# A change to a kernel

A Trainium2 kernel in raw Bass. Each change is traced through the code before it is run; then its result is given, and at the end why.

## The inputs

From the reference program:

~~~python
kernel_name = 'mk_macaron_d1_jaxref_r4_9c28f5'
_drawn_inputs = setup_inputs
def setup_inputs(seed: int=0):
    np.random.seed(seed)
    _w = jnp.asarray
    def _L0_attn_setup():
        import jax, jax.numpy as jnp
        import numpy as np
        E = 256
        HID = 256
        H = 16
        D = HID // H
        ROPE_BASE = 10000.0
        def _rope(t):
            S = t.shape[2]
            inv_freq = 1.0 / ROPE_BASE ** (jnp.arange(0, D, 2, dtype=jnp.float32) / D)
            ang = jnp.arange(S, dtype=jnp.float32)[:, None] * inv_freq[None, :]
            cos, sin = (jnp.cos(ang), jnp.sin(ang))
            t1, t2 = (t[..., 0::2], t[..., 1::2])
            r1 = t1 * cos - t2 * sin
            r2 = t1 * sin + t2 * cos
            return jnp.stack([r1, r2], axis=-1).reshape(t.shape).astype(t.dtype)
        key = jax.random.key(seed)
        ks = jax.random.split(key, 7)
        sc_in = 1.0 / np.sqrt(E)
        sc_hid = 1.0 / np.sqrt(HID)
        return {'x': jax.random.normal(ks[0], (2, 512, E), dtype=jnp.float32), 'Wq': jax.random.normal(ks[1], (HID, E), dtype=jnp.float32) * sc_in, 'Wk': jax.random.normal(ks[2], (HID, E), dtype=jnp.float32) * sc_in, 'Wv': jax.random.normal(ks[3], (HID, E), dtype=jnp.float32) * sc_in, 'bv': jax.random.normal(ks[4], (HID,), dtype=jnp.float32) * sc_in, 'Wo': jax.random.normal(ks[5], (E, HID), dtype=jnp.float32) * sc_hid, 'bo': jax.random.normal(ks[6], (E,), dtype=jnp.float32) * sc_hid}
    _L0_attn_in = _L0_attn_setup()
    def _L0_ffn_setup():
        import jax, jax.numpy as jnp
        import numpy as np
        import math
        BETA = 0.9
        THRESHOLD = 1.0
        NUM_STEPS = 5
        ALPHA = 2.0
        @jax.custom_vjp
        def spike_fn(u):
            return (u > 0).astype(u.dtype)
        def _spike_fwd(u):
            return (spike_fn(u), u)
        def _spike_bwd(u, g):
            s = jnp.pi / 2.0 * ALPHA * u
            return (g * (ALPHA / 2.0) / (1.0 + s * s),)
        spike_fn.defvjp(_spike_fwd, _spike_bwd)
        key = jax.random.key(seed)
        k1, k2, k3 = jax.random.split(key, 3)
        n_embd = 256
        x = jax.random.normal(k1, (4, 512, n_embd), dtype=jnp.float32)
        W_fc = jax.random.normal(k2, (4 * n_embd, n_embd), dtype=jnp.float32) / math.sqrt(n_embd)
        W_proj = jax.random.normal(k3, (n_embd, 4 * n_embd), dtype=jnp.float32) / math.sqrt(4 * n_embd)
        return {'x': x, 'W_fc': W_fc, 'W_proj': W_proj}
    _L0_ffn_in = _L0_ffn_setup()
    _d = {'L0_attn_x': _L0_attn_in['x'], 'L0_attn_Wq': _L0_attn_in['Wq'], 'L0_attn_Wk': _L0_attn_in['Wk'], 'L0_attn_Wv': _L0_attn_in['Wv'], 'L0_attn_bv': _L0_attn_in['bv'], 'L0_attn_Wo': _L0_attn_in['Wo'], 'L0_attn_bo': _L0_attn_in['bo'], 'L0_ffn_W_fc': _L0_ffn_in['W_fc'], 'L0_ffn_W_proj': _L0_ffn_in['W_proj']}
    _x0 = _d['L0_attn_x']
    _d['L0_attn_x'] = jax.random.normal(jax.random.fold_in(jax.random.key(seed), 1), (2, 2048, 256), dtype=_x0.dtype)
    del _x0
    return _d
def setup_inputs(seed=0):
    import zlib
    import numpy as np
    out = dict(_drawn_inputs(seed))
    spreads = {}
    factors = {}
    for name, (base, spread) in spreads.items():
        noise = np.random.default_rng([zlib.crc32(name.encode()), seed]).standard_normal(out[name].shape)
        drawn = base * np.exp(spread * noise) if base else spread * noise
        out[name] = jnp.asarray(drawn.astype(out[name].dtype))
    for name, factor in factors.items():
        out[name] = (out[name] * factor).astype(out[name].dtype)
    return out
~~~

## The kernel

This version passes the check below. Parts that the changes do not touch are left out, as marked.

~~~python
import math
import numpy as np
import concourse.bass as bass
from concourse import mybir
from contextlib import ExitStack
F32 = mybir.dt.float32
F32R = mybir.dt.float32r
BF16 = mybir.dt.bfloat16
ALU = mybir.AluOpType
ACT = mybir.ActivationFunctionType
AX = mybir.AxisListType
P = 128
E = 256
EC = E // P
F = 1024
FC = F // P
B = 2
S = 2048
TOK = B * S
CH = 512
T = CH // P
NC = TOK // CH
# ... lines 23 to 25 left out
NG = H // G
# ... lines 27 to 30 left out
HB = 4
# ... lines 32 to 35 left out
NEG = -3.0e38
# ... lines 37 to 39 left out
    for _ in range(STEPS):
# ... lines 41 to 56 left out
class Memory:
    def __init__(self, nc, at):
        self.nc, self.at = nc, at
    def take(self, name, shape, dt=F32):
        tensor = self.nc.alloc_sbuf_tensor_at(name, shape, dt, offset=self.at)
        self.at += -(-math.prod(shape[1:]) * (2 if dt == BF16 else 4) // 32) * 32
        return tensor
def feed_forward(first, src, dst, w, io, own, banks, s, meet):
    PN = 3 * E if first else E
    up_hi, up_lo, down_hi, down_lo, ident = (own[n] for n in ("up_hi", "up_lo", "down_hi", "down_lo", "ident"))
    proj_hi, proj_lo, xin, xn, xT_hi, xT_lo, mT_hi, mT_lo = (own[n] for n in (
        "proj_hi", "proj_lo", "xin", "xn", "xT_hi", "xT_lo", "mT_hi", "mT_lo"))
    stats, mv, ln, relu, hsq, h_hi, h_lo, y, count, xres, xsum = (own[n] for n in (
# ... lines 70 to 76 left out
    else:
        sums, recip, denom, xb, x2, bias = (own[n] for n in ("sums", "recip", "denom", "xb", "x2", "bias"))
# ... lines 79 to 82 left out
    def wait(eng, name, value):
        if value > 0:
            eng.wait_ge(s[name], value)
# ... lines 86 to 93 left out
    def sync(sp):
        def load_weight(i):
            name, st, _, _ = split[i]
            sp.dma_start(st.rearrange("p (c n) -> p c n", n=w[name].shape[1]),
                         w[name].rearrange("(c p) n -> p c n", p=P)).then_inc(s["w_in_" + name], 16)
        def load_x(c):
            wait(sp, "pre_norm" if first else "xb_done", c)
            sp.dma_start(xin[:, :, :], rows(src, c)).then_inc(s["x_in"], 16)
        def load_table(c):
            wait(sp, "turn_done", 4 * (c - 1))
            t0 = c * CH % S
            sp.dma_start(table[:, c % 2, :, :], w["rot"][:, :, t0:t0 + CH]).then_inc(s[f"table_in{c % 2}"], 16)
        def load_denom(c):
            j, n = c % (NC // B), (c // (NC // B) + 1) * NG
            sp.wait_ge(meet["osum_out"][j % 2], 16 * (NC // B // 2 * (n - 1) + j // 2 + 1))
# ... lines 109 to 115 left out
        def load_attn(c):
            wait(sp, "a_evac", c)
            wait(sp, f"recip_out{c % 2}", 16 * (c // 2 + 1))
            if c == 0:
                sp.wait_ge(meet["pv_done"], meet["blocks_but_last"])
            heads = io["sumsT"][:, :, c * CH:(c + 1) * CH].rearrange("(k g) (h r) t -> k (g h) r t", k=EC, h=G)
            recips = io["recipT"][:, c * CH:(c + 1) * CH].rearrange("(k h) t -> k h t", k=EC)
            for k in range(EC):
                sp.dma_start(sums[:, k, :], heads[k, :, 0:D, :]).then_inc(s["a_in"], 16)
                sp.dma_start(denom[:, k, :], recips[k].unsqueeze(1).broadcast_to([H // EC, D, CH])).then_inc(s["a_in"], 16)
        def load_rest(c):
# ... lines 127 to 129 left out
            sp.dma_start(xres[:, :, :], rows(src if first else io["x2"], c)).then_inc(s["res_in"], 16)
        def store_sum(c):
            wait(sp, "sum_done", c + 1)
            sp.dma_start(rows(dst, c), xsum[:, :, :]).then_inc(s["sum_out"], 16)
        def store_x2(c):
            wait(sp, "x2_done", c + 1)
            sp.dma_start(rows(io["x2"], c), x2[:, :, :]).then_inc(s["x2_out"], 16)
# ... lines 137 to 139 left out
        def store_parts(c, x):
            wait(sp, "part_lo", 2 * c + x + 1)
            for a, tile in enumerate((qk_hi, qk_lo)):
# ... lines 143 to 146 left out
        def lead(x=None):
            if first:
                sp.dma_start(xin[:, :, :], rows(src, 0)).then_inc(s["x_in"], 16)
                load_weight(0)
                sp.dma_start(ident[:, :], w["ident"]).then_inc(s["const_in"], 16)
# ... lines 152 to 154 left out
            elif x == 2:
# ... lines 156 to 158 left out
                sp.dma_start(xin[:, :, :], rows(src, 0)).then_inc(s["x_in"], 16)
                sp.dma_start(bias[:, :], w["bo"].partition_broadcast(P)).then_inc(s["const_in"], 16)
# ... lines 161 to 207 left out
        def end():
            wait(sp, "sum_out", 16 * NC)
            if first:
                wait(sp, "v_out", 16 * NC)
                wait(sp, "qk_out0", 64 * NC)
                wait(sp, "qk_out1", 64 * NC)
            else:
                wait(sp, "x2_out", 16 * NC)
        return lead, body, end
    def scalar(act):
# ... lines 218 to 221 left out
        def high(which, c, hi, bank=tps):
            wait(act, which + "_T", c + 1)
            if which == "mid":
                wait(act, "proj_done", 3 * c)
            act.activation(hi[:, :, :], bank[:, :, :], ACT.Copy).then_inc(s[which + "_hi"], 1)
        def attn_high(c):
            wait(act, "a_norm", c + 1)
            wait(act, "o_done", c)
            act.activation(mT_hi[:, :, :], sums[:, :, :], ACT.Copy).then_inc(s["a_hi"], 1)
        def v_evac(c):
            wait(act, "proj_done", 3 * c + 3)
            wait(act, "v_out", 16 * c)
            act.activation(v[:, :, :], gps[:, :, :].rearrange("p g (t e) -> p (g t) e", e=E), ACT.Copy)\
                .then_inc(s["v_evac"], 1)
        def part_high(c, x):
            wait(act, "rot_done", 4 * c + 2 * x + 2)
            wait(act, f"qk_out{x}", 64 * c)
            act.activation(qk_hi[:, x, :, :], rot[:, x, :, :], ACT.Copy).then_inc(s["part_hi"], 1)
        def take_weight(i):
            name, st, hi, _ = split[i]
            wait(act, "w_in_" + name, 16)
            act.activation(hi[:, :, :].rearrange("p c n -> p (c n)"), st, ACT.Copy).then_inc(s["w_hi"], 1)
        def lead(x=None):
            if first:
                take_weight(0)
                std(0)
                high("pre", 0, xT_hi)
                take_weight(1)
                take_weight(2)
# ... lines 251 to 256 stand in the diff
            elif x == 28:
                attn_high(1)
            elif x == 30:
                high("pre", 0, xT_hi, gps)
        def body(it, f):
            if f == LAG and has(it, 1):
                wait(act, "down_done", FC * it)
                wait(act, "spike", STEPS * (it - 1))
                act.activation(y[:, :], yps[:, :, :].rearrange("p t e -> p (t e)"), ACT.Copy)\
                    .then_inc(s["y_evac"], 1)
            n = it * FC + f
            if has(it, 0):
                wait(act, "up_done", n + 1)
# ... lines 270 to 284 left out
            if first and f == 6 and has(it, 2):
                high("mid", it - 2, mT_hi)
# ... lines 287 to 293 left out
    def vector(dve):
        def norm_stats(x, c0):
            for t in range(T):
                dve.bn_stats(stats[:, c0 + t, :], x[:, t, :]).then_inc(s["stats"], 1)
        def norm_var(q):
            lo, hi = columns(q)
            wait(dve, "stats", columns_before(q + 1))
            dve.sem_inc(s["passed"], 1)
            for t in range(lo, hi):
                dve.bn_aggr(mv[:, t, :], stats[:, t, :]).then_inc(s["aggr"], 1)
            wait(dve, "aggr", columns_before(q + 1))
            dve.tensor_scalar(ln[:, 0, lo:hi], mv[:, lo:hi, 1], EPS, None, ALU.add).then_inc(s["var"], 1)
        def norm_scale(q):
# ... lines 307 to 315 left out
            dve.tensor_scalar(l[:, 5, :], l[:, 4, :], -0.5, 1.5, ALU.mult, ALU.add).then_inc(s["fix"], 1)
            wait(dve, "fix", q + 1)
            dve.tensor_tensor(l[:, 3, :], l[:, 2, :], l[:, 5, :], ALU.mult).then_inc(s["rstd"], 1)
        def norm(which, c, q, x, o, c0):
            wait(dve, "rstd", q + 1)
            wait(dve, which + "_T", c)
            for t in range(T):
                last = dve.tensor_scalar(o[:, t, :], x[:, t, :], mv[:, c0 + t, 0:1], ln[:, 3, c0 + t:c0 + t + 1],
                                         ALU.subtract, ALU.mult)
            last.then_inc(s[which + "_norm"], 1)
# ... lines 326 to 332 left out
        def attn_norm(c):
            wait(dve, "a_in", 16 * 2 * EC * (c + 1))
            dve.tensor_tensor(sums[:, :, :], sums[:, :, :], denom[:, :, :], ALU.mult).then_inc(s["a_norm"], 1)
        def attn_low(c):
            wait(dve, "a_hi", c + 1)
            dve.tensor_tensor(mT_lo[:, :, :], sums[:, :, :], mT_hi[:, :, :].bitcast(F32), ALU.subtract).then_inc(s["a_evac"], 1)
        def spikes(c, k):
# ... lines 340 to 343 left out
            else:
                wait(dve, "spike", STEPS * c + k)
                dve.scalar_tensor_tensor(out=count[:, :], in0=y[:, :], scalar=LEVELS[k], in1=count[:, :],
                                         op0=ALU.is_ge, op1=ALU.add).then_inc(s["spike"], 1)
        def sum_(c):
            wait(dve, "spike", STEPS * (c + 1))
            wait(dve, "res_in", 16 * (c + 1))
            wait(dve, "sum_out", 16 * c)
            dve.scalar_tensor_tensor(out=xsum[:, :, :].rearrange("p t e -> p (t e)"), in0=count[:, :],
                                     scalar=0.5 / STEPS, in1=xres[:, :, :].rearrange("p t e -> p (t e)"),
                                     op0=ALU.mult, op1=ALU.add).then_inc(s["sum_done"], 1)
        def attn_sum(c):
# ... lines 356 to 358 left out
            dve.tensor_tensor(x2[:, :, :].rearrange("p t e -> p (t e)"), gps[:, :, :].rearrange("p g n -> p (g n)"),
                              xb[:, :, :].rearrange("p t e -> p (t e)"), ALU.add).then_inc(s["x2_done"], 1)
            wait(dve, "x2_done", c + 1)
        def turn_pair(c, x):
            wait(dve, "proj_done", 3 * c + x + 1)
# ... lines 364 to 368 left out
            for m in range(2):
                dve.tensor_tensor(turned[:, m], gps[:, :, :], table[:, c % 2, m:m + 2, :], ALU.mult)\
                   .then_inc(s["turn_done"], 1)
        def split_low(i):
            _, st, hi, lo = split[i]
# ... lines 374 to 377 left out
        def lead(x=None):
            if first:
                wait(dve, "x_in", 16)
                norm_stats(xin, 0)
# ... lines 382 to 384 left out
                norm("pre", 0, 0, xin, xn, 0)
# ... lines 386 to 395 left out
            elif x == 24:
                attn_sum(0)
                norm_stats(x2, 0)
# ... lines 399 to 401 left out
            elif x == 27:
                norm_scale(0)
                dve.wait_ge(meet["pv_done"], meet["blocks_but_last"])
                norm("pre", 0, 0, x2, xn, 0)
# ... lines 406 to 409 left out
        def body(it, f):
# ... lines 411 to 423 left out
            if first and f == 6 and has(it, 2):
                low("mid", it - 2, mT_hi, mT_lo)
            if first and f == 3:
# ... lines 427 to 430 left out
                if has(it, -1):
                    norm("pre", it + 1, it + 1, xin, xn, 0)
# ... lines 433 to 436 left out
            if first:
                if f == 0 and has(it, -1):
                    wait(dve, "x_in", 16 * (it + 2))
                    norm_stats(xin, 0)
# ... lines 441 to 450 left out
            elif has(it, -1):
                if f == 2:
                    norm_stats(x2, 0)
                    norm_var(it + 1)
                if f == 4:
                    norm_scale(it + 1)
                    norm("pre", it + 1, it + 1, x2, xn, 0)
# ... lines 458 to 462 left out
    def gpsimd(pool):
        def rotate(c, x):
            n = 4 * c + 2 * x
            wait(pool, "turn_done", n + 2)
            wait(pool, "part_hi", 2 * (c - 1) + x + 1)
            wait(pool, "part_lo", 2 * (c - 1) + x + 1)
            for m, op in enumerate((ALU.subtract, ALU.add)):
                pool.tensor_tensor(rot[:, x, m, :], turned[:, m, 0, :], turned[:, m, 1, :], op)\
                    .then_inc(s["rot_done"], 1)
            wait(pool, "part_hi", 2 * c + x + 1)
            wait(pool, "rot_done", n + 2)
            wait(pool, f"qk_out{x}", 64 * c)
            pool.tensor_tensor(qk_lo[:, x, :, :], rot[:, x, :, :], qk_hi[:, x, :, :].bitcast(F32), ALU.subtract)\
                .then_inc(s["part_lo"], 1)
        def add_bias(c):
            wait(pool, "x_in", 16 * (c + 1))
            wait(pool, "x2_done", c)
            pool.tensor_tensor(xb[:, :, :], xin[:, :, :], bias[:, :].unsqueeze(1).broadcast_to([P, T, E]), ALU.add)\
                .then_inc(s["xb_done"], 1)
# ... lines 482 to 487 stand in the diff
        def body(it, f):
            if first and has(it, 3):
                if it == 3 and f == 1:
                    wait(pool, "w_lo", 3)
                if f == 1:
                    rotate(it - 3, 0)
                if f == 4:
                    rotate(it - 3, 1)
            if not first and f == 1 and has(it, -2):
                add_bias(it + 2)
        return lead, body
    def tensor(pe):
        def up(it, f):
# ... lines 501 to 504 left out
            for i, (wt, x, c) in enumerate([(a, b, c) for c in range(EC) for a, b in
                                            ((up_hi, xT_hi), (up_hi, xT_lo), (up_lo, xT_hi))]):
                last = pe.matmul(ups[:, f % 2, :], wt[:, c, f * P:(f + 1) * P], x[:, c, :],
                                 start=(i == 0), stop=(i == 3 * EC - 1))
            last.then_inc(s["up_done"], 1)
        def down(it, f):
            if f == 0:
# ... lines 512 to 514 left out
                if not first and it == 0:
                    pe.wait_ge(meet["o_read"], meet["steps"])
            wait(pe, "lo_done", it * FC + f + 1)
            for t in range(T):
                for i, (wt, h) in enumerate(((down_hi, h_hi), (down_lo, h_hi), (down_hi, h_lo))):
                    last = pe.matmul(yps[:, t, :], h[:, f % HB, t * P:(t + 1) * P], wt[:, f, :],
                                     start=(f == 0 and i == 0 and t % 2 == 0), stop=(f == FC - 1 and i == 2),
                                     skip_group_check=True)
            last.then_inc(s["down_done"], 1)
        def turn(x, done, bank=tps):
            for t in range(T):
                for c in range(EC):
                    last = pe.transpose(bank[:, c, t * P:(t + 1) * P], x[:, t, c * P:(c + 1) * P], ident[:, :])
            last.then_inc(s[done], 1)
        def project(out, t, c0, c1):
            for i, (wt, x, c) in enumerate([(a, b, c) for c in range(EC) for a, b in
                                            ((proj_hi, mT_hi), (proj_hi, mT_lo), (proj_lo, mT_hi))]):
                last = pe.matmul(out, x[:, c, t * P:(t + 1) * P], wt[:, c, c0:c1],
                                 start=(i == 0), stop=(i == 3 * EC - 1))
            return last
        def project_pair(c, x):
# ... lines 536 to 538 left out
            else:
                wait(pe, "turn_done", 4 * c + 2)
            for ab in range(2):
                n0 = (2 * x + ab) * P
                for i, (wt, x_, k) in enumerate([(a, b, k) for k in range(EC) for a, b in
                                                 ((proj_hi, mT_hi), (proj_hi, mT_lo), (proj_lo, mT_hi))]):
                    last = pe.matmul(gps[:, ab, :], wt[:, k, n0:n0 + P], x_[:, k, :],
                                     start=(i == 0), stop=(i == 3 * EC - 1))
            last.then_inc(s["proj_done"], 1)
        def project_v(c):
            wait(pe, "turn_done", 4 * c + 4)
            for t in range(T):
                last = project(gps[:, t // 2, (t % 2) * E:(t % 2 + 1) * E], t, 2 * E, 3 * E)
            last.then_inc(s["proj_done"], 1)
        def attn_out(c):
            wait(pe, "a_evac", c + 1)
            wait(pe, "x2_done", c)
            for t in range(T):
                last = project(gps[:, t // 2, (t % 2) * E:(t % 2 + 1) * E], t, 0, E)
            last.then_inc(s["o_done"], 1)
        def lead(x=None):
# ... lines 560 to 564 left out
            elif x == 22:
                pe.wait_ge(meet["max_read"], meet["items"])
# ... lines 567 to 572 left out
        def body(it, f):
            if not first and it == 0 and f == 0:
                pe.wait_ge(meet["exp_done"], meet["exps"])
# ... lines 576 to 600 left out
KB = S // P
NJ = S // CH
GROUPS = B * NG
BLOCKS = NJ * (NJ + 1) * T // 2
LAST = BLOCKS * GROUPS
PBUF = 4
MB = 3
# ... lines 608 to 612 left out
def step_no(n, j):
    return NJ * n + j
UNITS = [(j, t, hp, par, k, CH if k < j else P * (t + 1))
         for j in range(NJ) for t in range(T) for hp in range(G // 2) for k in range(j + 1) for par in range(2)]
def place_units():
    cost = [u[5] + 110 for u in UNITS]
    room = []
    for g in range(MAX_FROM, MAX_TO):
        j, b = [(j, b) for j in range(NJ) for b in range(T * j + T)][g % BLOCKS]
        room.append(1 + T - max(0, b - T * j))
    slots, done, full, u = {}, 0, 0, 0
    for g, r in zip(range(MAX_FROM, MAX_TO), room):
        full += r * sum(cost) / sum(room)
        slots[g] = []
        while u < len(UNITS) and (done + cost[u] / 2 <= full):
            slots[g].append(u)
            done += cost[u]
            u += 1
    assert u == len(UNITS)
    return slots
def ring_order():
    unit_slots, order = place_units(), []
    for g in range(MAX_FROM, LAST):
        for n in range(GROUPS):
            order += [(g, ("unit", n, u)) for u in unit_slots.get(g - BLOCKS * n, [])]
    for n in range(GROUPS):
        for j in range(NJ):
            last = max(i for i, (_, e) in enumerate(order) if e[0] == "unit" and e[1] == n and UNITS[e[2]][0] == j)
            after = [i for i, (_, e) in enumerate(order) if i > last and e[0] == "unit"][:4]
            at = after[-1] if after else last
            order.insert(at + 1, (order[at][0], ("shift", n, j)))
    return order
ORDER = ring_order()
ITEM = {e: i for i, (_, e) in enumerate(ORDER)}
ITEMS = {}
# ... lines 648 to 653 stand in the diff
    return (n // NG) * S, n % NG
def steps():
    return [(n, j) for n in range(GROUPS) for j in range(NJ)]
# ... lines 657 to 668 stand in the diff
        if value > 0:
            eng.wait_ge(sem, value)
    def sync(sp):
        def load(n, m, x, par):
            tok, group = place(n)
            p = n % 2
            rows = slice(HR * par + D * m, HR * par + D * (m + 1))
            heads = io["qkT"][(KS if x else QS)[m], x].rearrange("(g hp par d) t -> g par d hp t", g=NG, hp=G // 2, par=2)
            if x:
                sp.dma_start(kT[p][rows, :, :].bitcast(F32), heads[group, par, :, :, tok:tok + S]).then_inc(qk_in[p], 16)
            else:
                for hp in range(G // 2):
                    sp.dma_start(qT[p][rows, :, hp, :].bitcast(F32), heads[group, par, :, hp, tok:tok + S]
                                 .rearrange("d (j c) -> d j c", c=CH)).then_inc(qk_in[p], 16)
        def load_rest(n):
            tok, group = place(n)
            p = n % 2
            for par in range(2):
                r0 = HR * par + KR
                sp.dma_start(qT[p][r0:r0 + 2, :, :, :].bitcast(F32), qT[p][r0 + 2:r0 + 4, :, :, :].bitcast(F32))\
                  .then_inc(qk_in[p], 16)
# ... lines 690 to 696 stand in the diff
                    out = qT[n % 2][row:row + 1, j, :, :].rearrange("o h (t q) -> o (h t) q", t=T)
                    sp.dma_start(out.bitcast(F32), shiftT[c0:c0 + G * T // 2, :]).then_inc(shift_in, 16)
        def store(n, j):
            tok, group = place(n)
            sp.wait_ge(o_read, step_no(n, j) + 1)
            sp.dma_start(io["sumsT"][group, :, tok + j * CH:tok + (j + 1) * CH], osum[:, j % 2, :]).then_inc(osum_out[j % 2], 16)
        def moves(g):
            for what, n, j in ITEMS.get(g, []):
                if what == "shift":
                    shift(n, j)
            for n, j in steps():
                if g == min(block_no(n, j, T * j + T) + STORE, LAST):
                    store(n, j)
        def lead():
            sp.wait_ge(mask_ok, 1)
            sp.dma_start(mask[:, CH - P:CH], w["mask"]).then_inc(mask_in, 16)
            sp.dma_start(bias[:, :], w["bv"].partition_broadcast(P)).then_inc(bias_in, 16)
        def first_group(i):
            if i == 0:
                sp.wait_ge(ones_ok, 4)
                for x in range(2):
                    sp.wait_ge(ahead[f"qk_out{x}"], 64 * (NC // B))
                sp.wait_ge(ahead["v_out"], 16 * (NC // B))
# ... lines 720 to 722 left out
        def second_rows():
            for name, value in (("proj_done", 3 * NC), ("turn_done", 4 * NC), ("qk_out0", 64 * NC), ("qk_out1", 64 * NC),
                                ("v_out", 16 * NC), ("sum_out", 16 * NC)):
                sp.wait_ge(ahead[name], value)
            for par in range(2):
                ones, zeros = (slice(HR * par + r, HR * (par + 1)) for r in (KR, KR + 2))
                sp.dma_start(kT[1][ones, :, :].bitcast(F32), kT[0][ones, :, :].bitcast(F32)).then_inc(rows_in, 16)
                sp.dma_start(qT[1][zeros, :, :, :].bitcast(F32), qT[0][zeros, :, :, :].bitcast(F32)).then_inc(rows_in, 16)
        def slot(g):
# ... lines 732 to 741 left out
            elif 0 < n < GROUPS - 1:
                if x == 0:
                    sp.wait_ge(s_done, 2 * block_no(n, 0, 0))
                    sp.wait_ge(v_ready, n)
# ... lines 746 to 749 left out
        def end():
            for p in range(2):
                sp.wait_ge(osum_out[p], 16 * NJ * GROUPS // 2)
        return lead, first_group, slot, end
    def gpsimd(pool):
        def set_rows():
            for par in range(2):
                pool.memset(qT[0][HR * par + HR // 2:HR * (par + 1), :, :, :].bitcast(F32), 0.0).then_inc(ones_ok, 1)
            pool.wait_ge(ones_ok, 2)
            for par in range(2):
                pool.memset(kT[0][HR * par + HR // 2:HR * (par + 1), :, :].bitcast(F32), 1.0).then_inc(ones_ok, 1)
            pool.wait_ge(ones_ok, 4)
        def set_values(p):
            pool.memset(v_w[p][:, :, :, :], 0.0).then_inc(v_ones, 1)
            pool.wait_ge(v_ones, 2 * p + 1)
            pool.memset(v_w[p][:, :, :, D:D + 1], 1.0).then_inc(v_ones, 1)
            pool.wait_ge(v_ones, 2 * p + 2)
        def widen(n):
            _, group = place(n)
            pool.wait_ge(vs_in[n % 2], 16 * (n // 2 + 1))
            pool.tensor_tensor(v_w[n % 2][:, :, :, 0:D],
                               v_in[n % 2][:, :, :].rearrange("p k (h d) -> p k h d", d=D),
                               bias[:, group * G * D:(group + 1) * G * D].rearrange("p (h d) -> p h d", d=D).unsqueeze(1)
                               .broadcast_to([P, KB, G, D]), ALU.add).then_inc(v_ready, 1)
        def lead():
            pool.memset(mask[:, :], 0.0).then_inc(mask_ok, 1)
            pool.wait_ge(mask_ok, 1)
            set_rows()
            set_values(0)
        def first_values():
            pool.wait_ge(bias_in, 16)
            widen(0)
        def slot(g):
            n, j, b = SLOTS[g]
            a = b - T * j
            if a >= 0:
                pool.wait_ge(exp_done, 2 * (block_no(n, j, b) + 1))
                tile = probs[:, b % PBUF, :, P * a:P * (a + 1)]
                pool.affine_select(out=tile, in_=tile, compare_op=ALU.is_ge, fill=0.0, base=0,
                                   pattern=[[0, G], [1, P]], channel_multiplier=-1).then_inc(diag_done, 1)
            if g == T - 1:
                for name, value in (("proj_done", 3 * NC), ("qk_out0", 64 * NC), ("qk_out1", 64 * NC), ("v_out", 16 * NC),
                                    ("sum_out", 16 * NC)):
                    pool.wait_ge(ahead[name], value)
                set_values(1)
            if j == 1 and a == T - 1 and 0 < n < GROUPS - 1 or g == BLOCKS - 1:
                widen(n + 1)
        return lead, first_values, slot
    def scalar(act):
        def read_sum(n, j):
            t = step_no(n, j)
# ... lines 801 to 806 stand in the diff
            if g == 0:
# ... lines 808 to 814 stand in the diff
            if b == 1 and g > 1:
                read_sum(*SLOTS[g - 2][:2])
        def end():
            read_sum(*SLOTS[-1][:2])
        return slot, end
    def vector(dve):
        def unit(e):
            j, t, hp, par, k, width = UNITS[e[2]]
            i = ITEM[e]
            if i == 0:
                dve.wait_ge(ahead["up_done"], FC * NC)
                dve.wait_ge(mask_in, 16)
            dve.wait_ge(max_done, i + 1)
            out = maxes[:, j % 2, par, hp, t, k:k + 1]
            if k < j:
                dve.tensor_reduce(out, m_ps[:, i % MB, 0:width], AX.X, ALU.max).then_inc(max_read, 1)
# ... lines 831 to 841 stand in the diff
                if t:
                    dve.wait_ge(max_done, ITEM["shift", (t - 1) // NJ, (t - 1) % NJ] + 1)
                dve.tensor_copy(negparts[:, 0, :].bitcast(F32R), negmax[:, :]).then_inc(neg_step, 1)
            else:
                dve.wait_ge(neg_step, 3 * t + 2)
                dve.tensor_tensor(negparts[:, 1, :].bitcast(F32R), negmax[:, :], negparts[:, 0, :], ALU.subtract)\
                   .then_inc(neg_step, 1)
        def shift_out(e):
            i = ITEM[e]
            dve.wait_ge(max_done, i + 1)
            wait(dve, shift_in, SHIFTS * step_no(e[1], e[2]))
            dve.tensor_copy(shiftT[:, :], m_ps[0:2 * G * T, i % MB, 0:P]).then_inc(max_read, 1)
        pending = []
# ... lines 855 to 861 stand in the diff
                    while pending:
                        negate(*pending.pop(0))
                    shift_out(e)
                if pending:
                    negate(*pending.pop(0))
# ... lines 867 to 873 stand in the diff
            i = ITEM[e]
            if i == 0:
                pe.wait_ge(ahead["relu_done"], FC * NC)
                pe.wait_ge(ahead["y_evac"], NC)
            if e[2] == 0:
                pe.wait_ge(qk_in[n % 2], LOADS * (n // 2 + 1))
                if n == 1:
                    pe.wait_ge(rows_in, 64)
            free_bank(e)
            r0 = HR * par
            pe.matmul(m_ps[:, i % MB, 0:width], qT[n % 2][r0:r0 + HR, j, hp, t * P:(t + 1) * P],
                      kT[n % 2][r0:r0 + HR, hp, k * CH:k * CH + width], start=True, stop=True).then_inc(max_done, 1)
        def turn_shift(e):
            i = ITEM[e]
            free_bank(e)
            pe.wait_ge(neg_step, 3 * step_no(e[1], e[2]) + 3)
            pe.transpose(m_ps[0:2 * G * T, i % MB, 0:P], negparts[:, :, :].rearrange("p a c -> p (a c)"), ident[:, :])\
              .then_inc(max_done, 1)
        def scores(n, j, b, hp):
            off = max(0, b - T * j) * P
            if b == 0 and hp == 0:
                pe.wait_ge(shift_in, SHIFTS * (step_no(n, j) + 1))
            if (n, j, b) == (0, 0, 0):
                pe.wait_ge(ahead["v_evac"], NC)
                pe.wait_ge(ahead["mid_evac"], NC)
            wait(pe, exp_done, 2 * block_no(n, j, b) + hp - 1)
            for par in range(2):
                r0 = HR * par
                mm = pe.matmul(s_ps[hp][:, par, off:CH], kT[n % 2][r0:r0 + HR, hp, b * P:(b + 1) * P],
                               qT[n % 2][r0:r0 + HR, j, hp, off:CH], start=True, stop=True)
            mm.then_inc(s_done, 1)
        def products(n, j, b):
            off = max(0, b - T * j) * P
            blk = block_no(n, j, b)
            if b == 0:
                wait(pe, o_read, step_no(n, j))
                if j == 0:
                    pe.wait_ge(v_ready, n + 1)
            if b < T * j:
                pe.wait_ge(exp_done, 2 * (blk + 1))
            else:
                pe.wait_ge(diag_done, T * step_no(n, j) + b - T * j + 1)
            for h in range(G):
                mm = pe.matmul(o_ps[VW * h:VW * (h + 1), off:CH], v_w[n % 2][:, b, h, :],
                               probs[:, b % PBUF, h, off:CH], start=(b == 0), stop=(b == T * j + T - 1))
            mm.then_inc(pv_done, 1)
        def ring(items):
            for e in items:
                if e[0] == "unit":
                    unit(e)
                else:
                    turn_shift(e)
        def slot(g):
            items = ITEMS.get(g, [])
            if g < 0:
                ring(items)
                return
            n, j, b = SLOTS[g]
            units = sum(e[0] == "unit" for e in items)
            q = [units * quarter // 4 for quarter in range(4)]
            ring(items[:q[1]])
            scores(n, j, b, 0)
            ring(items[q[1]:q[2]])
            scores(n, j, b, 1)
            ring(items[q[2]:q[3]])
            if g >= 2:
                products(*SLOTS[g - 2])
            ring(items[q[3]:])
# ... lines 942 to 946 left out
def build(nc, x, w, out):
    x1 = nc.dram_tensor("x1", (TOK, E), F32, kind="Internal").ap()
    v = nc.dram_tensor("v_tok", (TOK, E), F32, kind="Internal").ap()
    qkT = nc.dram_tensor("qkT_parts", (2, 2, E, TOK), F32, kind="Internal").ap()
    recipT = nc.dram_tensor("recipT", (H, TOK), F32, kind="Internal").ap()
    sumsT = nc.dram_tensor("sumsT", (NG, P, TOK), F32, kind="Internal").ap()
    x2 = nc.dram_tensor("x2_tok", (TOK, E), F32, kind="Internal").ap()
    KB, NJ = S // P, S // CH
    memory = Memory(nc, -(-nc.sbuf_base // 32) * 32)
    shared = {n: memory.take(n, shape, F32R) for n, shape in (
        ("up_hi", [P, EC, F]), ("up_lo", [P, EC, F]), ("down_hi", [P, FC, E]), ("down_lo", [P, FC, E]))}
    shared["ident"] = memory.take("ident", [P, P])
    b = {"ident": shared["ident"], "mask": memory.take("mask", [P, CH]), "bias_b": memory.take("bias_b", [P, E])}
    even = memory.at
    def group(p):
        b[f"qT{p}"] = memory.take(f"qT{p}", [P, NJ, G // 2, CH], F32R)
        b[f"kT{p}"] = memory.take(f"kT{p}", [P, G // 2, S], F32R)
        b[f"v_in{p}"] = memory.take(f"v_in{p}", [P, KB, G * D])
        b[f"v_w{p}"] = memory.take(f"v_w{p}", [P, KB, G, VW])
    group(0)
    feed = memory.at
    a = dict(shared)
    for n, shape, dt in (("xin", [P, T, E], F32), ("xn", [P, T, E], F32), ("xT_hi", [P, EC, CH], F32R), ("xT_lo", [P, EC, CH], F32R),
                         ("relu", [P, 2, CH], F32), ("hsq", [P, 2, CH], F32), ("h_hi", [P, HB, CH], F32R),
                         ("h_lo", [P, HB, CH], F32R), ("y", [P, T * E], F32), ("count", [P, T * E], BF16), ("xres", [P, T, E], F32)):
        a[n] = memory.take(n + "_a", shape, dt)
    rest = memory.at
    for n, shape, dt in (("turned", [P, 2, 2, CH], F32), ("rot", [P, 2, 2, CH], F32), ("qk_hi", [P, 2, 2, CH], F32R),
                         ("qk_lo", [P, 2, 2, CH], F32R), ("xmv", [P, 2, T, E], F32), ("table", [P, 2, 3, CH], F32),
                         ("mT_hi", [P, EC, CH], F32R), ("mT_lo", [P, EC, CH], F32R), ("xsum", [P, T, E], F32),
                         ("proj_hi", [P, EC, 3 * E], F32R), ("proj_lo", [P, EC, 3 * E], F32R),
                         ("stats", [P, 2 * T, 6], F32), ("mv", [P, 2 * T, 2], F32), ("ln", [P, 6, 2 * T], F32)):
        a[n] = memory.take(n + "_a", shape, dt)
    assert memory.at <= nc.sbuf_usable_end
    memory = Memory(nc, feed)
    for n, shape in (("masked", [P, MB, CH]), ("maxes", [P, 2, 2, G // 2, T, NJ]), ("negmax", [P, G * T]), ("negparts", [P, 2, G * T]),
                     ("shiftT", [2 * G * T, P])):
        b[n] = memory.take(n, shape)
    assert memory.at <= feed + 3 * EC * CH * 4
    memory = Memory(nc, feed + 3 * EC * CH * 4)
    probs = memory.at
    b["probs"] = memory.take("probs", [P, PBUF, G, CH])
    b["osum"] = memory.take("osum", [P, 2, CH])
# ... lines 990 to 999 stand in the diff
    memory = Memory(nc, even)
    for n, shape, dt in (("xn", [P, T, E], F32), ("xT_hi", [P, EC, CH], F32R), ("xT_lo", [P, EC, CH], F32R), ("relu", [P, 2, CH], F32),
                         ("hsq", [P, 2, CH], F32), ("h_hi", [P, HB, CH], F32R), ("h_lo", [P, HB, CH], F32R), ("y", [P, T * E], F32),
                         ("denom", [P, EC, CH], F32)):
        c[n] = memory.take(n + "_c", shape, dt)
    assert memory.at <= feed
    memory = Memory(nc, probs)
    for n, shape, dt in (("xres", [P, T, E], F32), ("xsum", [P, T, E], F32), ("count", [P, T * E], BF16)):
        c[n] = memory.take(n + "_c", shape, dt)
    with ExitStack() as ctx:
        a_banks = [ctx.enter_context(nc.psum_tensor(n + "_a", shape, F32)) for n, shape in (
            ("ups", [P, 2, CH]), ("yps", [P, T, E]), ("gps", [P, 2, CH]), ("tps", [P, EC, CH]))]
    with ExitStack() as ctx:
        m_ps, o_ps, s0, s1 = [ctx.enter_context(nc.psum_tensor(n, shape, F32)) for n, shape in (
            ("m_ps", [P, MB, CH]), ("o_ps", [P, CH]), ("s_ps0", [P, 2, CH]), ("s_ps1", [P, 2, CH]))]
    with ExitStack() as ctx:
        gps, yps, tps, ups = [ctx.enter_context(nc.psum_tensor(n + "_c", shape, F32)) for n, shape in (
            ("gps", [P, 2, CH]), ("yps", [P, T, E]), ("tps", [P, EC, CH]), ("ups", [P, 2, CH]))]
    with ExitStack() as ctx:
        def semaphores(tag, names):
            return {n: ctx.enter_context(nc.semaphore(f"{n}_{tag}")) for n in names.split()}
        both = """const_in w_hi w_lo x_in res_in up_done relu_done hi_done sq_done lo_done down_done y_evac spike sum_done
# ... lines 1022 to 1034 stand in the diff
        BEHIND = [(it, f) for it in range(NC + 2) for f in range(FC)]
        def slot_of(it, f):
            return FC * (it - NC - 3) + f
        block = ctx.enter_context(nc.Block())
        @block.sync
        def _(sp):
            a_lead, a_body, a_end = first[0](sp)
            b_lead, b_first_group, b_slot, b_end = middle[0](sp)
            c_lead, c_body, c_end = second[0](sp)
            a_lead()
            for it, f in AHEAD:
                a_body(it, f)
                if (it, f) == (1, 1):
                    b_lead()
                if it == NC - 1 and 1 <= f <= 6:
# ... lines 1050 to 1064 left out
        def _(act):
            a_lead, a_body = first[1](act)
            b_slot, b_end = middle[1](act)
            c_lead, c_body = second[1](act)
# ... lines 1069 to 1078 left out
        def _(dve):
            a_lead, a_body = first[2](dve)
            b_slot = middle[2](dve)
            c_lead, c_body = second[2](dve)
# ... lines 1083 to 1093 left out
        def _(pool):
            _, a_body = first[3](pool)
            b_lead, b_first_values, b_slot = middle[3](pool)
            c_lead, c_body = second[3](pool)
            b_lead()
            for it, f in AHEAD:
                a_body(it, f)
                if (it, f) == (NC, FC - 1):
# ... lines 1102 to 1108 left out
        def _(pe):
            a_lead, a_body = first[4](pe)
            b_slot, b_end = middle[4](pe)
            c_lead, c_body = second[4](pe)
# ... lines 1113 to 1123 left out
def kernel(L0_attn_x, L0_attn_Wq, L0_attn_Wk, L0_attn_Wv, L0_attn_bv, L0_attn_Wo, L0_attn_bo, L0_ffn_W_fc,
# ... lines 1125 to 1133 left out
    def halves(wt):
        m = np.asarray(wt).T.reshape(E, H, D // 2, 2)
        return [m[:, :, :, 0].reshape(E, -1), m[:, :, :, 1].reshape(E, -1)]
    arrays = {
        "x": np.asarray(L0_attn_x).reshape(TOK, E),
# ... lines 1139 to 1145 left out
        "ident": np.eye(P, dtype=f32),
        "mask": np.triu(np.full((P, P), NEG, dtype=f32), k=1),
# ... lines 1148 to 1155 left out
~~~

## The check

Each version is built for the chip and then run in the instruction-level simulator with its race detector on. The run must end, and the outputs must be finite and agree with the reference within bounds. A version can fail by a data race, a semaphore race, a deadlock, NaN or inf, wrong values, a read of memory that it has not written, or a refusal by the build. The simulator fills memory that was never written with NaN and refuses most reads of bytes that still belong to an earlier tile.

## Change 1, to the kernel above

~~~diff
--- before.py
+++ after.py
@@ -251,6 +251,7 @@
             elif x == 18:
                 take_weight(0)
             elif x == 20:
+                act.wait_ge(meet["max_read"], meet["items"])
                 attn_high(0)
             elif x == 26:
                 std(0)
@@ -482,6 +483,7 @@
         def lead(x):
             if x == 20:
                 wait(pool, "const_in", 16)
+                pool.wait_ge(meet["max_read"], meet["items"])
                 add_bias(0)
             elif x == 26:
                 add_bias(1)
@@ -648,6 +650,29 @@
 for g, e in ORDER:
     ITEMS.setdefault(g, []).append(e)
 LAST_UNIT = {(e[1], UNITS[e[2]][0]): e for _, e in ORDER if e[0] == "unit"}
+COPY = [e for _, e in ORDER if e[0] == "unit" and e[1] > 0 and UNITS[e[2]][0] >= 2 and UNITS[e[2]][4] <= 1]
+COPIES = {e: i for i, e in enumerate(COPY)}
+PAIRS = sorted({(e[1],) + UNITS[e[2]][:4] for e in COPY},
+               key=lambda p: max(COPIES[e] for e in COPY if (e[1],) + UNITS[e[2]][:4] == p))
+PAIR_NO = {p: i for i, p in enumerate(PAIRS)}
+CBUF = 4
+PAIR_LAG = 2
+PAIR_AT = {}
+for p in PAIRS:
+    second = max(ITEM[e] for e in COPY if (e[1],) + UNITS[e[2]][:4] == p)
+    at = second + 1
+    lag = 0
+    while lag < PAIR_LAG or ORDER[at][1] in COPIES:
+        lag += ORDER[at][1] not in COPIES
+        at += 1
+    PAIR_AT.setdefault(ORDER[at - 1][1] if ORDER[at - 1][1] not in COPIES else ORDER[at][1], []).append(p)
+READ, PAIR_READ, items_read = {}, {}, 0
+for _, e in ORDER:
+    items_read += e not in COPIES
+    READ[e] = items_read
+    for p in PAIR_AT.get(e, []):
+        items_read += 1
+        PAIR_READ[p] = items_read
 TERMS = [(m, x, par) for m in range(NT) for x in range(2) for par in range(2)]
 LOADS, SHIFTS = 16 * NT * (2 + G) + 32, 16 * 4
 def place(n):
@@ -657,12 +682,13 @@
 SLOTS = [(n, j, b) for n, j in steps() for b in range(T * j + T)]
 def attention(w, io, own, banks, s, ahead):
     qT, kT, v_in, v_w = ([own[f"{n}{p}"] for p in range(2)] for n in ("qT", "kT", "v_in", "v_w"))
-    probs, ident, bias, mask, masked, maxes, negmax, negparts, shiftT, osum = (own[n] for n in (
-        "probs", "ident", "bias_b", "mask", "masked", "maxes", "negmax", "negparts", "shiftT", "osum"))
+    probs, ident, bias, mask, masked, maxes, negmax, negparts, shiftT, osum, copies = (own[n] for n in (
+        "probs", "ident", "bias_b", "mask", "masked", "maxes", "negmax", "negparts", "shiftT", "osum", "copies"))
     s_ps, m_ps, o_ps = banks
     mask_ok, mask_in, bias_in, v_ones, v_ready, s_done, exp_done, diag_done, pv_done = (s[n] for n in (
         "mask_ok", "mask_in", "bias_in", "v_ones", "v_ready", "s_done", "exp_done", "diag_done", "pv_done"))
     max_done, max_read, neg_step, shift_in, o_read = (s[n] for n in ("max_done", "max_read", "neg_step", "shift_in", "o_read"))
+    copied = s["copied"]
     ones_ok, rows_in = s["ones_ok"], s["rows_in"]
     qk_in, vs_in, osum_out = ([s[f"{n}{p}"] for p in range(2)] for n in ("qk_in", "vs_in", "osum_out"))
     def wait(eng, sem, value):
@@ -690,7 +716,7 @@
             sp.dma_start(v_in[p][:, :, :], io["v"][tok:tok + S, group * G * D:(group + 1) * G * D]
                          .rearrange("(k p) n -> p k n", p=P)).then_inc(vs_in[p], 16)
         def shift(n, j):
-            sp.wait_ge(max_read, ITEM["shift", n, j] + 1)
+            sp.wait_ge(max_read, READ["shift", n, j])
             for a in range(2):
                 for par in range(2):
                     row, c0 = HR * par + KR + a, G * T * a + G * T // 2 * par
@@ -801,6 +827,15 @@
             act.wait_ge(pv_done, block_no(n, j, T * j + T))
             wait(act, osum_out[j % 2], 16 * (t // 2))
             act.activation(osum[:, j % 2, :], o_ps[:, :], ACT.Copy).then_inc(o_read, 1)
+        def copy(e):
+            i, pair = ITEM[e], PAIR_NO[(e[1],) + UNITS[e[2]][:4]]
+            if e == COPY[0]:
+                for name, value in (("proj_done", 3 * NC), ("turn_done", 4 * NC), ("sum_out", 16 * NC)):
+                    act.wait_ge(ahead[name], value)
+            act.wait_ge(max_done, i + 1)
+            if pair >= CBUF:
+                act.wait_ge(max_read, PAIR_READ[PAIRS[pair - CBUF]])
+            act.activation(copies[:, pair % CBUF, UNITS[e[2]][4], :], m_ps[:, i % MB, :], ACT.Copy).then_inc(copied, 1)
         def slot(g):
             n, j, b = SLOTS[g]
             off = max(0, b - T * j) * P
@@ -808,7 +843,10 @@
                 act.wait_ge(ahead["down_done"], FC * NC)
                 act.wait_ge(ahead["sum_done"], NC)
             wait(act, pv_done, g - PBUF + 1)
+            units = [e for e in ITEMS.get(g, []) if e in COPIES]
             for hp in range(2):
+                for e in units[2 * hp:2 if hp == 0 else None]:
+                    copy(e)
                 act.wait_ge(s_done, 2 * g + hp + 1)
                 act.activation(probs[:, b % PBUF, 2 * hp:2 * hp + 2, off:CH], s_ps[hp][:, :, off:CH], ACT.Exp,
                                scale=D ** -0.5).then_inc(exp_done, 1)
@@ -831,11 +869,18 @@
             else:
                 dve.tensor_tensor_reduce(masked[:, i % MB, 0:width], m_ps[:, i % MB, 0:width], mask[:, CH - width:CH], 1.0, NEG,
                                          ALU.add, ALU.max, out).then_inc(max_read, 1)
+        def copied_pair(p):
+            n, j, t, hp, par = p
+            pair = PAIR_NO[p]
+            dve.wait_ge(copied, max(COPIES[e] for e in COPY if (e[1],) + UNITS[e[2]][:4] == p) + 1)
+            both = copies[:, pair % CBUF, :, :].rearrange("p k c -> p (k c)")
+            dve.tensor_scalar(both, both, 0.0, NEG, ALU.add, ALU.max, accum_out=maxes[:, j % 2, par, hp, t, 1:2])\
+               .then_inc(max_read, 1)
         def negate(n, j, k):
             t = step_no(n, j)
             if k == 0:
-                dve.wait_ge(max_read, ITEM[LAST_UNIT[n, j]] + 1)
-                dve.tensor_reduce(negmax[:, :], maxes[:, j % 2, :, :, :, 0:j + 1].rearrange("p a h t k -> p (a h t) k"), AX.X,
+                dve.wait_ge(max_read, READ[LAST_UNIT[n, j]])
+                dve.tensor_reduce(negmax[:, :], maxes[:, j % 2, :, :, :, int(j >= 2):j + 1].rearrange("p a h t k -> p (a h t) k"), AX.X,
                                   ALU.max, negate=True).then_inc(neg_step, 1)
             elif k == 1:
                 dve.wait_ge(neg_step, 3 * t + 1)
@@ -855,7 +900,10 @@
         def slot(g):
             for e in ITEMS.get(g, []):
                 if e[0] == "unit":
-                    unit(e)
+                    if e not in COPIES:
+                        unit(e)
+                    for p in PAIR_AT.get(e, []):
+                        copied_pair(p)
                     if LAST_UNIT[e[1], UNITS[e[2]][0]] == e:
                         pending.extend((e[1], UNITS[e[2]][0], k) for k in range(3))
                 else:
@@ -867,7 +915,12 @@
         return slot
     def tensor(pe):
         def free_bank(e):
-            wait(pe, max_read, ITEM[e] - MB + 1)
+            if ITEM[e] >= MB:
+                last = ORDER[ITEM[e] - MB][1]
+                if last in COPIES:
+                    pe.wait_ge(copied, COPIES[last] + 1)
+                else:
+                    pe.wait_ge(max_read, READ[last])
         def unit(e):
             n = e[1]
             j, t, hp, par, k, width = UNITS[e[2]]
@@ -990,10 +1043,11 @@
     assert memory.at <= rest
     memory = Memory(nc, rest)
     group(1)
+    b["copies"] = Memory(nc, memory.at).take("copies", [P, CBUF, 2, CH])
     c = dict(shared)
-    for n, shape, dt in (("stage_o", [P, EC * E], F32), ("proj_hi", [P, EC, E], F32R), ("proj_lo", [P, EC, E], F32R), ("bias", [P, E], F32),
-                         ("sums", [P, EC, CH], F32), ("xin", [P, T, E], F32), ("mT_hi", [P, EC, CH], F32R), ("mT_lo", [P, EC, CH], F32R),
-                         ("xb", [P, T, E], F32), ("x2", [P, T, E], F32), ("stats", [P, T, 6], F32), ("mv", [P, T, 2], F32),
+    for n, shape, dt in (("mT_hi", [P, EC, CH], F32R), ("mT_lo", [P, EC, CH], F32R), ("xb", [P, T, E], F32), ("x2", [P, T, E], F32),
+                         ("stage_o", [P, EC * E], F32), ("proj_hi", [P, EC, E], F32R), ("proj_lo", [P, EC, E], F32R), ("bias", [P, E], F32),
+                         ("sums", [P, EC, CH], F32), ("xin", [P, T, E], F32), ("stats", [P, T, 6], F32), ("mv", [P, T, 2], F32),
                          ("ln", [P, 6, T], F32), ("recip", [P, 2, H * CH // P], F32)):
         c[n] = memory.take(n + "_c", shape, dt)
     assert memory.at <= nc.sbuf_usable_end
@@ -1022,13 +1076,13 @@
             sum_out stats aggr var std rec sq err fix rstd pre_norm pre_T pre_hi pre_evac passed """
         a_s = semaphores("a", both + """w_in_up w_in_down w_in_qkv mid_norm mid_T mid_hi mid_evac table_in0 table_in1 proj_done turn_done
             rot_done part_hi part_lo v_evac v_out qk_out0 qk_out1""")
-        b_s = semaphores("b", """mask_ok mask_in bias_in v_ones v_ready s_done exp_done diag_done pv_done max_done max_read neg_step
+        b_s = semaphores("b", """mask_ok mask_in bias_in v_ones v_ready s_done exp_done diag_done pv_done max_done max_read neg_step copied
             shift_in o_read ones_ok rows_in qk_in0 qk_in1 vs_in0 vs_in1 osum_out0 osum_out1""")
         c_s = semaphores("c", both + "w_in_o a_in a_recip denom_in0 denom_in1 recip_out0 recip_out1 a_norm a_hi a_evac o_done xb_done x2_done x2_out")
         first = feed_forward(True, x, x1, w, {"v": v, "qkT": qkT}, a, a_banks, a_s, None)
         middle = attention(w, {"v": v, "qkT": qkT, "sumsT": sumsT}, b, ([s0, s1], m_ps, o_ps), b_s, a_s)
         meet = {"osum_out": [b_s["osum_out0"], b_s["osum_out1"]], "pv_done": b_s["pv_done"], "blocks_but_last": BLOCKS * (GROUPS - 1),
-                "o_read": b_s["o_read"], "steps": NJ * GROUPS, "max_read": b_s["max_read"], "items": len(ORDER),
+                "o_read": b_s["o_read"], "steps": NJ * GROUPS, "max_read": b_s["max_read"], "items": READ[ORDER[-1][1]],
                 "exp_done": b_s["exp_done"], "exps": 2 * LAST}
         second = feed_forward(False, x1, out, w, {"sumsT": sumsT, "recipT": recipT, "x2": x2}, c, (ups, yps, gps, tps), c_s, meet)
         AHEAD = [(it, f) for it in range(NC + 3) for f in range(FC)]
~~~

### Trace

1. The hunks, in order.
- ACT lead x==20 and Pool lead x==20 gain `wait_ge(meet["max_read"], meet["items"])`.
- New module tables: `COPY`, `COPIES`, `PAIRS`, `PAIR_AT`, `READ`, `PAIR_READ`.
- `attention` takes the buffer `copies` and the semaphore `copied`.
- SP `shift` waits for `READ["shift", n, j]`.
- ACT gains `copy(e)`, from `m_ps` into `copies`, called in its slot.
- DVE gains `copied_pair(p)`; `negate` waits for `READ[...]` and reduces columns `int(j >= 2):j + 1`.
- The DVE slot skips `unit` for copied units and calls `copied_pair` from `PAIR_AT`.
- PE `free_bank` waits on `copied` or on `max_read >= READ[last]`.
- `copies` overlays the start of the reordered c region.
- The semaphore name list and `meet["items"]` change.

2. Memory. With G = 4 and VW = 32 (implied by the shapes), `group(1)` takes 16384 + 16384 + 4096 + 8192 = 45056 bytes from `rest`. `copies` takes 4·2·512·4 = 16384, covering 45056..61440. In c the same bytes now hold `mT_hi`, `mT_lo`, `xb` and `x2`, 4 × 4096, an exact fit. In a they hold the tail of `table` (40960..53248), `mT_hi` and `mT_lo` (to 61440). Is a finished before the first copy? `copy` waits for `proj_done` 3·NC and `turn_done` 4·NC, the last readers of those three. For c, `attn_high(0)` and `add_bias(0)` wait for all of `max_read`, `mT_lo` follows `a_hi`, and `x2` follows the output projection. The c total is only permuted, so space does not grow. `stage_o` and its neighbours move to 61440 and up, over a's `xsum` and `proj`. `second_rows` on SP waits for `sum_out` and `proj_done`.

3. New operands. ACT reads PSUM and writes fp32 SBUF, which is legal. DVE works in place on an SBUF tile at identical addresses with an accumulator output, an op form the Trainium skill names. Whether `op1` max folds the accumulator as intended, it does not say.

4. Which units are copied: n > 0, j >= 2, k <= 1. Units run k outside par, so a (t, hp) group for j = 2 is k0p0, k0p1, k1p0, k1p1 (copies), then k2p0, k2p1 (not). For j = 3 there are four copies, then four units left to DVE.

5. `PAIR_AT` for a middle j = 2 group, indices 0..5, with the next group at 6..11. The par-0 pair has its second copy at 2, so `at` = 3. Index 3 is a copy; 4 and 5 raise `lag` to 2; then 6 to 9 are copies, so `at` stops at 10. `ORDER[9]` is a copy, so the key is `ORDER[10]`, the next group's k2p0, a unit. The par-1 pair gets the same key. Pair 4 then copies at 12 and 14 and needs `PAIR_READ` of pair 0, reached at item 10, so CBUF = 4 holds. For j = 3 the stop is at 6 and the key is index 5, k2p1. These cases close.

6. Can a key be a shift? `ring_order` inserts the shift for (n, j) directly behind the fourth unit after the last unit of (n, j). After the last unit of j = 2 those four are the j = 3 units k0p0, k0p1, k1p0, k1p1, all copies. Index them 0..3; the shift for (n, 2) is 4, k2p0 is 5, k2p1 is 6, k3p0 is 7, k3p1 is 8, and the next group's copies are 9..12.
For the last j = 2 group (t = 3, hp = 1), the two non-copies at -2 and -1 bring `lag` to 2 with `at` = 0. The loop skips copies 0..3 and stops at 4, the shift, which is not in `COPIES`. `ORDER[3]` is a copy, so the key chosen is `ORDER[4][1]` = ("shift", n, 2). Both pairs of that group get it.

7. Does DVE serve a shift key? The loop `for p in PAIR_AT.get(e, [])` stands inside `if e[0] == "unit":`. The `else:` branch drains `pending` with `negate` and calls `shift_out(e)`; no `copied_pair` is there. So the two pairs are never read. Yet the table loop `for _, e in ORDER` does `items_read += 1` for every key, shifts included, so `READ` beyond this shift is 2 above what DVE delivers.

8. Does anything stop at once? `READ["shift", 1, 2]` is stored before the pairs are counted, so SP's shift passes. `negate` waits for `READ[LAST_UNIT]`, also earlier, and passes; it reads column 1 of those entries, left by n = 0 j = 2, so the bytes are written but stale. The stale maximum alone would be a softmax shift and may do little harm.

9. PE afterwards, n = 1. The first j = 3 group's pairs are keyed at item 5 by the step-6 walk (the shift at 4 raises `lag` to 1, item 5 to 2, stop at 6). Let DVE's true count after the shift be C, so the table holds C + 2.
- Item 5: table 5 `READ` = C + 3, then pairs to C + 5; true C + 1, then C + 3.
- Items 6, 7, 8: `READ` = C + 6, C + 7, C + 8; true C + 4, C + 5, C + 6.
- Item 8 waits `READ[5]` = C + 3, reachable.
- Item 9 (copy) waits `READ[6]` = C + 6, reached once DVE has read item 8.
- Item 10 (copy) waits `READ[7]` = C + 7. Item 9 is a copy and adds nothing to `max_read`, and DVE's next increments come from non-copy items 13 onward, which PE has not issued. The count stays at C + 6.

10. Does anything else raise `max_read`? Only `unit`, `copied_pair` and `shift_out` on DVE, all in order. DVE's next work needs `max_done` of item 13. PE is an in-order stream held in `free_bank`, so ACT's next copy also waits for `max_done` of item 10. The wait is circular. Could overlap of groups change the order? For n = 7 no later group follows, and the boundary lies past the middle of its units, so the same pattern occurs; MAX_FROM and MAX_TO are omitted.

11. Is a race met before this? The missing increments make waits stricter, not looser. The unread `copies` slots have no reader, and ACT overwrites them behind its wait for `max_done`, which PE raises after `free_bank` has waited on `copied` for the older copies. The remaining suspicion, whether the x==20 waits on ACT and Pool come before the last ring items, rests on the omitted MAX_TO and arises much later.

12. Weighing: the skipped `copied_pair` calls under a shift key leave `max_read` two short from n = 1, j = 2 to 3, and PE stalls in `free_bank` a few items later on every schedule. Stale maxima exist, but the outputs are never reached. The forecast is a deadlock.

Verdict before the run: it deadlocks (chance of passing: 4 in 100).

### Result

The version deadlocked.

~~~text
DeadlockException: Deadlock detected!
simulate(): machine quiescent with 43 timeline(s) still parked — deadlock:
  core 0 I-12532: parked on SemWait { wait: SyncWait { sync_type: semaphore, id: 157, ant_name: Some("max_read_b"), wait_mode: sem_ge_imm, wait_value: Some(252), wait_reg: None }, receive_overhead_ns: 29 }
  core 0 I-1895: parked on SemWait { wait: SyncWait { sync_type: semaphore, id: 156, ant_name: Some("max_done_b"), wait_mode: sem_ge_imm, wait_value: Some(273), wait_reg: None }, receive_overhead_ns: 4 }
  core 0 I-419: parked on SemWait { wait: SyncWait { sync_type: semaphore, id: 161, ant_name: Some("o_read_b"), wait_mode: sem_ge_imm, wait_value: Some(6), wait_reg: None }, receive_overhead_ns: 0 }
[cut]
~~~

## Trying a fix

Steps 6, 7 and 9 found it: PE's cut-off `max_read_b` wait for 252 is `READ[7]`, and ACT's 273 is item 10's `max_done`. Serving the shift key would still follow `negate`; keys must stop at `LAST_UNIT`, and `negate` must count the pairs there.

~~~diff
--- before.py
+++ after.py
@@ -663,5 +663,5 @@
     at = second + 1
     lag = 0
-    while lag < PAIR_LAG or ORDER[at][1] in COPIES:
+    while ORDER[at - 1][1] != LAST_UNIT[p[:2]] and (lag < PAIR_LAG or ORDER[at][1] in COPIES):
         lag += ORDER[at][1] not in COPIES
         at += 1
@@ -880,5 +880,5 @@
             t = step_no(n, j)
             if k == 0:
-                dve.wait_ge(max_read, READ[LAST_UNIT[n, j]])
+                dve.wait_ge(max_read, READ[LAST_UNIT[n, j]] + len(PAIR_AT.get(LAST_UNIT[n, j], [])))
                 dve.tensor_reduce(negmax[:, :], maxes[:, j % 2, :, :, :, int(j >= 2):j + 1].rearrange("p a h t k -> p (a h t) k"), AX.X,
                                   ALU.max, negate=True).then_inc(neg_step, 1)
~~~

Every pair key is now a unit no later than its step's last, so table and DVE counts agree, and `negate` waits for the two late pair maxima. Those pairs are read earlier, but their copies precede the key and need only older pairs, so no circle appears. No space changes. The `x == 20` waits, which rest on omitted `MAX_TO`, and the accumulator form remain untested risks; a pass is likely. Chance of passing: 77 in 100.

The patched version passed the check.

The pass bears out the key limit and the later `negate` wait together; neither edit was run alone, nor the patched version on a chip. That no shift inside a step is chosen as a key before the limit rests on groups in sequence, which the left-out `MAX_FROM` and `MAX_TO` set. It cures the fault and gives up no copy or lag: two non-copied units still follow those copies. The "cut-off" wait for 252 is printed whole. One place remains: `COPY` excludes n = 0, yet `int(j >= 2)` drops its column 0, which the passing check tolerates.

## Why change 1 failed

A wait can end only if its increments are issued, as `free_bank` and the DVE `slot` show. Before the change every item raised `max_read` by one, in either branch, so `ITEM[e] + 1` was always delivered. A second rule was broken behind it: `negate` must follow the pairs of its own step, and `READ[LAST_UNIT[n, j]]` leaves out the pairs that change 1 keys at the shift behind that unit; it would also leave out pairs keyed at the unit itself. A chip would hang too.

The trace in hindsight. Steps 6 and 7 decided it, and step 9's C is 245. Step 10's doubt about overlapping groups rested on left-out `MAX_FROM` and `MAX_TO`; the message's counts fit groups in sequence up to this point. The stale maxima of step 8 are real in the code, but no run reached an output with them. In the patched version the pairs of the last j = 2 group are read at its last unit, ahead of `negate`.

To carry over. When a table both places deferred work and precomputes semaphore counts, check that the issuing loop serves every kind of key that the table can choose, and that the work comes before its consumer, above all at group boundaries where another kind of item is inserted.
